# A change to a kernel

A Trainium2 kernel in Tile. Each change is traced through the code before it is run; then its result is given, and at the end why.

## The kernel

This version passes the check below. Lines that stand in the diff are not repeated here, as marked.

~~~python
# ... lines 1 to 3 stand in the diff
from concourse import mybir
from concourse.bass import ts
from concourse.masks import make_identity
from concourse._compat import with_exitstack
F32 = mybir.dt.float32
I32 = mybir.dt.int32
AF = mybir.ActivationFunctionType
# ... lines 11 to 16 stand in the diff
NH = 16
# ... lines 18 to 23 stand in the diff
    x, ctx_in, cond = a["x"], a["ctx_1024"], a["cond_1024"]
    B, N, _ = x.shape
    S = ctx_in.shape[1]
    NT = N // P
    MLP = a["L1_xcond_W_mlp1"].shape[1]
    MC = MLP // P
    const = ctx.enter_context(tc.tile_pool(name="const", bufs=1))
    xpool = ctx.enter_context(tc.tile_pool(name="xres", bufs=1))
    wpool = ctx.enter_context(tc.tile_pool(name="weights", bufs=5))
    rowp = ctx.enter_context(tc.tile_pool(name="rows", bufs=2))
    small = ctx.enter_context(tc.tile_pool(name="small", bufs=4))
    def load_w(name, u, rows=False, pool=wpool):
        t = pool.tile([P, KC, H], F32, tag="w", name=f"w_{name}_{u}")
        w = a[name]
        src = w[ts(u, H), :] if rows else w[:, ts(u, H)]
# ... lines 39 to 57 stand in the diff
        col_at[name] = n_cols
        n_cols += n
    bcol = const.tile([P, n_cols], F32, name="bcol")
    mod_q = const.tile([P, 8, B], F32, name="mod_q")
    mod_kv = const.tile([P, 8, B], F32, name="mod_kv")
    mod_l1 = const.tile([P, 24, B], F32, name="mod_l1")
    csT = const.tile([P, KC, B], F32, name="csT")
    gate_a = const.tile([B, H], F32, name="gate_a")
    gate_m = const.tile([B, H], F32, name="gate_m")
    def bias_cols(name, n=1, at=0):
        c = col_at[name] + at
        return bcol[:, c : c + n]
    def mod_unit(wname, bname, u, dst, psp, tag, gate=None, plus_one=False):
        w = load_w(wname, u)
        ps = psp.tile([P, H], F32, tag=tag, name=f"mod_ps_{wname}_{u}")
        if gate is not None:
            for k in range(KC):
                nc.tensor.matmul(
                    ps[:B, :], lhsT=csT[:, k, :], rhs=w[:, k, :],
                    start=(k == 0), stop=(k == KC - 1),
                )
            b_row = load_row(bname, u, "bv", parts=B)
            nc.vector.tensor_tensor(gate, ps[:B, :], b_row, ALU.add)
            return
        for j in range(KC):
            for k in range(KC):
                nc.tensor.matmul(
                    ps[:, j * B : (j + 1) * B], lhsT=w[:, k, ts(j, P)], rhs=csT[:, k, :],
                    start=(k == 0), stop=(k == KC - 1),
                )
        d = dst[:, KC * u : KC * (u + 1), :]
        nc.vector.tensor_tensor(
            d,
            ps[:, : KC * B].rearrange("p (j b) -> p j b", b=B),
            bias_cols(bname, KC, KC * u).unsqueeze(2).to_broadcast([P, KC, B]),
            ALU.add,
        )
        if plus_one:
            nc.vector.tensor_scalar(d, d, 1.0, None, ALU.add)
    xr = [None] * B
    with tc.tile_pool(name="setup", bufs=1) as sp, tc.tile_pool(
        name="setup_ps", bufs=2, space=PSUM
    ) as spp:
        c_sb = sp.tile([B, H], F32, name="c_sb")
        nc.sync.dma_start(out=c_sb, in_=cond)
        brow = sp.tile([n_cols, P], F32, name="brow")
        for name, n in col_names:
            at = col_at[name]
            nc.sync.dma_start(
                out=brow[at : at + n, :],
                in_=a[name][0 : n * P].rearrange("(c p) -> c p", p=P),
            )
        cs = sp.tile([B, H], F32, name="cs")
        nc.scalar.activation(cs, c_sb, AF.Silu)
# ... lines 112 to 117 stand in the diff
        nc.vector.tensor_copy(csT.rearrange("p k b -> p (k b)"), cp[:, : KC * B])
        mod_unit("L0_xcond_Wss_kv", "L0_xcond_bss_kv", 0, mod_kv, spp, "ps", plus_one=True)
        mod_unit("L0_xcond_Wss_kv", "L0_xcond_bss_kv", 1, mod_kv, spp, "ps")
        mod_unit("L0_xcond_Wss_q", "L0_xcond_bss_q", 0, mod_q, spp, "ps", plus_one=True)
        mod_unit("L0_xcond_Wss_q", "L0_xcond_bss_q", 1, mod_q, spp, "ps")
        for b in range(B):
            xr[b] = xpool.tile([P, NT, H], F32, name=f"x_{b}")
            nc.sync.dma_start(out=xr[b], in_=x[b].rearrange("(t p) d -> p t d", p=P))
            if b == 0:
                w_l0 = [load_w("L0_xcond_Wkv", 0), load_w("L0_xcond_Wkv", 1),
                        load_w("L0_xcond_Wq", 0), load_w("L0_xcond_Wp", 0)]
    def ln_stats(tiles, rows, eps, nm):
        n = len(tiles)
        mv = small.tile([P, NT, 2], F32, tag="mv", name=f"mv_{nm}")
        for i, t in enumerate(tiles):
            st = small.tile([P, 6], F32, tag="st", name=f"st_{nm}_{i}")
            nc.vector.bn_stats(st[:rows], t)
            nc.vector.bn_aggr(mv[:rows, i, :], st[:rows])
        v = small.tile([P, NT], F32, tag="ln_v", name=f"lnv_{nm}")
        y = small.tile([P, NT], F32, tag="ln_y", name=f"lny_{nm}")
        t = small.tile([P, NT], F32, tag="ln_t", name=f"lnt_{nm}")
        v, y, t = v[:rows, :n], y[:rows, :n], t[:rows, :n]
        nc.vector.tensor_scalar(v, mv[:rows, :n, 1], eps, None, ALU.add)
        nc.vector.tensor_scalar(
            y.bitcast(I32), v.bitcast(I32), -0.5, RSQRT_SEED, ALU.mult, ALU.add
        )
        nc.vector.tensor_scalar(v, v, -0.5, None, ALU.mult)
        for _ in range(4):
            nc.vector.tensor_tensor(t, y, y, ALU.mult)
            nc.vector.tensor_tensor(t, t, v, ALU.mult)
            nc.vector.scalar_tensor_tensor(y, t, 1.5, y, ALU.add, ALU.mult)
        return mv, y
    def normalise(dst, src, mv, y, i, rows):
# ... lines 151 to 163 stand in the diff
                nc.tensor.transpose(pt[:, ts(t, P)], xh[:, t, ts(k, P)], ident)
            o = pool.tile([P, N], F32, tag="xnT", bufs=bufs, name=f"xnT_{nm}{b}_{k}")
            if scale is None:
                nc.scalar.copy(o, pt)
            else:
                nc.scalar.activation(
# ... lines 170 to 186 stand in the diff
        if gate is not None:
            nc.gpsimd.tensor_tensor(tmp, tmp, gate, ALU.mult)
        nc.gpsimd.tensor_tensor(xr[b][:, t, :], xr[b][:, t, :], tmp, ALU.add)
    def gate_rows(gate, b, pool, psp, nm):
        ps = psp.tile([P, H], F32, tag="m", name=f"gate_ps_{nm}{b}")
        nc.tensor.matmul(ps, lhsT=sel[:, b, :], rhs=gate, start=True, stop=True)
# ... lines 193 to 281 stand in the diff
                    mx = small.tile([P, 2, NT], F32, tag="mx", name=f"mx_{nmf}_{i}")
                    nc.vector.tensor_reduce(mx, sv, AX.X, ALU.max)
                    p = work.tile([P, 2, NT, S], F32, tag="p", bufs=4, name=f"p_{nmf}_{i}")
                    nc.vector.tensor_tensor(
# ... lines 286 to 375 stand in the diff
                        sc[h // 2][:, h % 2, :],
                        lhsT=qT[ts(h, HD), ts(t, P)], rhs=kT[ts(h, HD), :],
                        start=True, stop=True,
                    )
                ps = []
# ... lines 381 to 410 stand in the diff
                            po[ts(h, HD), ts(t, P)],
                            lhsT=v[k][:, fc * P + h * HD : fc * P + (h + 1) * HD],
                            rhs=pTs[h // 2][:, h % 2, ts(k, P)],
# ... lines 414 to 453 stand in the diff
                dict(plus_one=False), dict(plus_one=True), dict(gate=gate_m),
# ... lines 455 to 471 stand in the diff
    with tc.tile_pool(name="mlp", bufs=2) as mlp, tc.tile_pool(
        name="mlp_w", bufs=MC // KC - 1
    ) as mlp_w, tc.tile_pool(
        name="ps_mlp", bufs=4, space=PSUM
    ) as ps_p:
        w_m2 += [
# ... lines 478 to 493 stand in the diff
                )
                hT.append(ht)
            g = gate_rows(gate_m, b, mlp, ps_p, "m")
            if b + 1 < B:
                xT = prelude(b + 1)
            for t in range(NT):
                py = ps_p.tile([P, H], F32, tag="m", name=f"y_ps_{b}_{t}")
                for j in range(MC):
                    nc.tensor.matmul(
                        py, lhsT=hT[j][:, ts(t, P)], rhs=w_m2[j // KC][:, j % KC, :],
                        start=(j == 0), stop=(j == MC - 1),
                    )
                add_residual(b, t, py, bo_row, g, mlp, "m")
                nc.sync.dma_start(out=out[b, ts(t, P), :], in_=xr[b][:, t, :])
_INS = [
    "x", "ctx_1024", "cond_1024",
    "L0_xcond_Wq", "L0_xcond_bq", "L0_xcond_Wkv", "L0_xcond_bkv", "L0_xcond_Wp", "L0_xcond_bp",
    "L0_xcond_Wss_q", "L0_xcond_bss_q", "L0_xcond_Wss_kv", "L0_xcond_bss_kv",
    "L1_xcond_W_mod", "L1_xcond_b_mod", "L1_xcond_W_qkv", "L1_xcond_b_qkv",
    "L1_xcond_W_proj", "L1_xcond_b_proj", "L1_xcond_W_qc", "L1_xcond_b_qc",
    "L1_xcond_W_kvc", "L1_xcond_b_kvc", "L1_xcond_W_cproj", "L1_xcond_b_cproj",
    "L1_xcond_W_mlp1", "L1_xcond_b_mlp1", "L1_xcond_W_mlp2", "L1_xcond_b_mlp2",
]
def kernel(**inputs):
    import numpy as _np
    import concourse.bacc as _bacc
    import concourse.tile as _tile
    from concourse import mybir as _mybir
    from concourse.bass_utils import run_bass_kernel_spmd as _run
    nc = _bacc.Bacc("TRN2", target_bir_lowering=False, num_devices=1)
    arrays, args = {}, {}
    for name in _INS:
        v = _np.ascontiguousarray(inputs[name])
        arrays[f"in_{name}_dram"] = v
        args[name] = nc.dram_tensor(
            f"in_{name}_dram", v.shape, _mybir.dt.from_np(v.dtype), kind="ExternalInput"
        ).ap()
    shape = arrays["in_x_dram"].shape
    out = nc.dram_tensor("out_0_dram", shape, _mybir.dt.float32, kind="ExternalOutput").ap()
    with _tile.TileContext(nc) as tc:
        tile_pixart_block(tc, args, out)
    r = _run(nc, [arrays], core_ids=[0])
    return r.results[0]["out_0_dram"]
~~~

## The check

Each version is built for the chip and then run in the instruction-level simulator with its race detector on. The run must end, and the outputs must be finite and agree with the reference within bounds. A version can fail by a data race, a semaphore race, a deadlock, NaN or inf, wrong values, a read of memory that it has not written, or a refusal by the build. The simulator fills memory that was never written with NaN and refuses most reads of bytes that still belong to an earlier tile. Tile gives a tile its slot at its first write; tiles of one tag take their slots in the order in which the code first writes them, while other ready work may be reordered; a deadlock over slots is found when the kernel is built.

## Change 1, to the kernel above

~~~diff
--- before.py
+++ after.py
@@ -1,3 +1,4 @@
+from collections import deque
 from contextlib import ExitStack
 import concourse.bass as bass
 import concourse.tile as tile
@@ -11,6 +12,7 @@
 ALU = mybir.AluOpType
 AX = mybir.AxisListType
 PSUM = bass.MemoryType.PSUM
+ENG = mybir.EngineType
 P = 128
 H = 512
 KC = H // P
@@ -18,6 +20,39 @@
 HD = H // NH
 SCALE = HD ** -0.5
 RSQRT_SEED = float(0x5F3759DF)
+class Filler:
+    def __init__(self):
+        self.q = deque()
+        self.done = set()
+        self.credit = 0.0
+    def add(self, key, gen):
+        self.q.append((key, gen))
+    def step(self):
+        while self.q:
+            key, gen = self.q[0]
+            try:
+                next(gen)
+                return True
+            except StopIteration:
+                self.done.add(key)
+                self.q.popleft()
+        return False
+    def pump(self, n):
+        self.credit += n
+        while self.credit >= 1.0:
+            self.credit -= 1.0
+            if not self.step():
+                self.credit = 0.0
+                return
+    def need(self, key):
+        while key not in self.done:
+            assert self.q, key
+            if not self.step():
+                break
+        assert key in self.done, key
+    def drain(self):
+        while self.step():
+            pass
 @with_exitstack
 def tile_pixart_block(ctx: ExitStack, tc: tile.TileContext, a: dict, out: bass.AP):
     nc = tc.nc
@@ -39,19 +74,17 @@
         nc.sync.dma_start(out=t, in_=src.rearrange("(k p) f -> p k f", p=P))
         return t
     def load_row(name, u, tag, parts=P):
-        t = rowp.tile([parts, H], F32, tag=tag, name=f"row_{name}_{u}")
+        t = rowp.tile([parts, H], F32, tag=tag, bufs=1 if tag == "bv" else 2, name=f"row_{name}_{u}")
         nc.sync.dma_start(out=t, in_=a[name][ts(u, H)].partition_broadcast(parts))
         return t
     ident = const.tile([P, P], F32, name="ident")
     make_identity(nc, ident)
     sel = const.tile([B, B, P], F32, name="sel")
     nc.vector.tensor_copy(sel, ident[:B, :B].unsqueeze(2).to_broadcast([B, B, P]))
-    sel4 = const.tile([4, 4, HD], F32, name="sel4")
-    nc.vector.tensor_copy(sel4, ident[:4, :4].unsqueeze(2).to_broadcast([4, 4, HD]))
     col_names = [
         ("L0_xcond_bss_q", 8), ("L0_xcond_bss_kv", 8), ("L1_xcond_b_mod", 24),
-        ("L0_xcond_bq", 4), ("L0_xcond_bkv", 4), ("L1_xcond_b_qkv", 8),
-        ("L1_xcond_b_qc", 4), ("L1_xcond_b_kvc", 4), ("L1_xcond_b_mlp1", MC),
+        ("L0_xcond_bq", 4), ("L0_xcond_bkv", 8), ("L1_xcond_b_qkv", 12),
+        ("L1_xcond_b_qc", 4), ("L1_xcond_b_kvc", 8), ("L1_xcond_b_mlp1", MC),
     ]
     col_at, n_cols = {}, 0
     for name, n in col_names:
@@ -112,6 +145,10 @@
         bp = spp.tile([P, H], F32, tag="ps", name="bcol_ps")
         nc.tensor.transpose(bp[:, :n_cols], brow, ident[:n_cols, :n_cols])
         nc.vector.tensor_copy(bcol, bp[:, :n_cols])
+        for name in ("L0_xcond_bq", "L1_xcond_b_qkv", "L1_xcond_b_qc"):
+            nc.vector.tensor_scalar(
+                bias_cols(name, KC), bias_cols(name, KC), SCALE, None, ALU.mult
+            )
         cp = spp.tile([P, H], F32, tag="ps", name="csT_ps")
         for k in range(KC):
             nc.tensor.transpose(cp[:, k * B : (k + 1) * B], cs[:, ts(k, P)], ident[:B, :B])
@@ -151,13 +188,12 @@
         nc.vector.tensor_scalar(
             dst, src, mv[:rows, i, 0:1], y[:, i : i + 1], ALU.subtract, ALU.mult
         )
-    def ln_T(b, eps, nm, pool, psp, scale=None, shift=None, bufs=6):
+    def ln_T(b, eps, nm, pool, psp, res, scale=None, shift=None, bufs=5):
         xb = xr[b]
         mv, y = ln_stats([xb[:, t, :] for t in range(NT)], P, eps, f"{nm}{b}")
         xh = pool.tile([P, NT, H], F32, tag="xh", bufs=1, name=f"xh_{nm}{b}")
         for t in range(NT):
             normalise(xh[:, t, :], xb[:, t, :], mv, y, t, P)
-        res = []
         for k in range(KC):
             pt = psp.tile([P, H], F32, tag="t", name=f"lnT_ps_{nm}{b}_{k}")
             for t in range(NT):
@@ -170,17 +206,22 @@
                     o, pt, AF.Identity, bias=shift[:, k, b : b + 1], scale=scale[:, k, b : b + 1]
                 )
             res.append(o)
-        return res
+            yield
     def mm_T(ps, w, j, xT):
         for k in range(KC):
             nc.tensor.matmul(
                 ps, lhsT=w[:, k, ts(j, P)], rhs=xT[k], start=(k == 0), stop=(k == KC - 1)
             )
+            yield
     def mm_N(ps, w, xT, cols):
         for k in range(KC):
             nc.tensor.matmul(
                 ps, lhsT=xT[k][:, cols], rhs=w[:, k, :], start=(k == 0), stop=(k == KC - 1)
             )
+            yield
+    def run(gen):
+        for _ in gen:
+            pass
     def add_residual(b, t, ps, b_row, gate, pool, nm):
         tmp = pool.tile([P, H], F32, tag="res", bufs=2, name=f"res_{nm}{b}_{t}")
         nc.vector.tensor_tensor(tmp, ps, b_row, ALU.add)
@@ -193,89 +234,85 @@
         g = pool.tile([P, H], F32, tag="gate", bufs=1, name=f"gate_{nm}{b}")
         nc.scalar.copy(g, ps)
         return g
-    with tc.tile_pool(name="work", bufs=2) as work, tc.tile_pool(
-        name="ps_s", bufs=2, space=PSUM
-    ) as ps_s, tc.tile_pool(name="ps_m", bufs=2, space=PSUM) as ps_m:
-        def finish_heads(o_ps, sums, nm):
-            rc = small.tile([P, NT, 4], F32, tag="rc", name=f"rc_{nm}")
-            nc.vector.reciprocal(rc, sums)
-            rt = ps_m.tile([P, H], F32, tag="t", name=f"rt_{nm}")
-            for t in range(NT):
-                nc.tensor.transpose(rt[:4, ts(t, P)], rc[:, t, :], ident)
-            rts = work.tile([4, H], F32, tag="rts", bufs=1, name=f"rts_{nm}")
-            nc.vector.tensor_copy(rts, rt[:4, :])
-            bc = ps_m.tile([P, H], F32, tag="m", name=f"bc_{nm}")
-            nc.tensor.matmul(
-                bc, lhsT=sel4.rearrange("k h d -> k (h d)"), rhs=rts, start=True, stop=True
-            )
-            o = work.tile([P, H], F32, tag="oT", bufs=5, name=f"oT_{nm}")
-            nc.scalar.copy(o, bc)
-            nc.vector.tensor_tensor(o, o_ps, o, ALU.mult)
-            return o
-        def cross_phase(nm, eps, w, names, modulated, between=None):
+    with tc.tile_pool(name="ps_s", bufs=2, space=PSUM) as ps_s, tc.tile_pool(
+        name="ps_m", bufs=2, space=PSUM
+    ) as ps_m:
+        def cross_phase(nm, eps, w, names, modulated, work, stack, between=None):
             w_k, w_v, w_q, w_o = w
-            bq, bkv, bv_row, bo_row = names
-            st = [None] * B
-            def prelude(b):
-                cx = work.tile([P, H], F32, tag="v", bufs=5, name=f"cx_{nm}{b}")[:S, :]
+            bq, bkv, bo_row = names
+            R = B * S
+            HB = R // 2
+            kT = work.tile([P, KC, R], F32, tag="ckT", bufs=1, name=f"ckT_{nm}")
+            vs = work.tile([S, B, H], F32, tag="cv", bufs=1, name=f"cv_{nm}")
+            prep = tc.alloc_tile_pool(name=f"prep_{nm}", bufs=2)
+            cT = prep.tile([P, KC, R], F32, tag="cT", bufs=1, name=f"cT_{nm}")
+            for b in range(B):
+                cx = prep.tile([S, H], F32, tag="cx", bufs=2, name=f"cx_{nm}{b}")
                 nc.sync.dma_start(out=cx, in_=ctx_in[b])
                 mv, y = ln_stats([cx], S, eps, f"c{nm}{b}")
                 normalise(cx, cx, mv, y, 0, S)
                 pt = ps_m.tile([P, H], F32, tag="t", name=f"cT_ps_{nm}{b}")
                 for k in range(KC):
                     nc.tensor.transpose(pt[:, ts(k, S)], cx[:, ts(k, P)], ident[:S, :S])
-                cT = work.tile([P, N], F32, tag="kT", bufs=3, name=f"cT_{nm}{b}")
-                cT = cT[:, : KC * S].rearrange("p (k s) -> p k s", s=S)
-                if modulated:
-                    for k in range(KC):
+                for k in range(KC):
+                    d = cT[:, k, ts(b, S)]
+                    if modulated:
                         nc.vector.tensor_scalar(
-                            cT[:, k, :], pt[:, ts(k, S)],
+                            d, pt[:, ts(k, S)],
                             mod_kv[:, k, b : b + 1], mod_kv[:, KC + k, b : b + 1],
                             ALU.mult, ALU.add,
                         )
-                else:
+                if not modulated:
                     nc.vector.tensor_copy(
-                        cT, pt[:, : KC * S].rearrange("p (k s) -> p k s", s=S)
-                    )
-                cTk = [cT[:, k, :] for k in range(KC)]
-                pk = ps_m.tile([P, H], F32, tag="m", name=f"kT_ps_{nm}{b}")
-                for j in range(KC):
-                    mm_T(pk[:, ts(j, S)], w_k, j, cTk)
-                kT = work.tile([P, N], F32, tag="kT", bufs=3, name=f"ckT_{nm}{b}")
-                kT = kT[:, : KC * S].rearrange("p (k s) -> p k s", s=S)
-                nc.vector.tensor_tensor(
-                    kT, pk[:, : KC * S].rearrange("p (k s) -> p k s", s=S),
-                    bias_cols(bkv, KC).unsqueeze(2).to_broadcast([P, KC, S]), ALU.add,
-                )
+                        cT[:, :, ts(b, S)], pt[:, : KC * S].rearrange("p (k s) -> p k s", s=S)
+                    )
                 pv = ps_m.tile([P, H], F32, tag="m", name=f"cv_ps_{nm}{b}")
-                mm_N(pv[:S, :], w_v, cTk, slice(0, S))
-                v = work.tile([P, H], F32, tag="v", bufs=5, name=f"cv_{nm}{b}")[:S, :]
-                nc.vector.tensor_tensor(v, pv[:S, :], bv_row[:S, :], ALU.add)
-                if modulated:
-                    xT = ln_T(b, eps, nm, work, ps_m, mod_q[:, 0:KC, :], mod_q[:, KC:, :])
-                else:
-                    xT = ln_T(b, eps, nm, work, ps_m)
-                st[b] = (kT, v, xT, [])
+                for k in range(KC):
+                    nc.tensor.matmul(
+                        pv[:S, :], lhsT=cT[:, k, ts(b, S)], rhs=w_v[:, k, :],
+                        start=(k == 0), stop=(k == KC - 1),
+                    )
+                nc.scalar.copy(vs[:, b, :], pv[:S, :])
+            for j in range(KC):
+                for g in range(2):
+                    pk = ps_m.tile([P, H], F32, tag="m", name=f"ckT_ps_{nm}{j}_{g}")
+                    for k in range(KC):
+                        nc.tensor.matmul(
+                            pk[:, :HB], lhsT=w_k[:, k, ts(j, P)], rhs=cT[:, k, ts(g, HB)],
+                            start=(k == 0), stop=(k == KC - 1),
+                        )
+                    nc.scalar.activation(
+                        kT[:, j, ts(g, HB)], pk[:, :HB], AF.Identity, bias=bias_cols(bkv, 1, j)
+                    )
+            prep.release()
+            work = stack.enter_context(tc.tile_pool(name=f"work_{nm}", bufs=2))
+            fill = Filler()
+            st = [dict(xT=[], q={}, o=[]) for _ in range(B)]
             def queries(b, fc):
                 pq = ps_m.tile([P, H], F32, tag="m", name=f"q_ps_{nm}{b}_{fc}")
-                mm_T(pq, w_q, fc, st[b][2])
+                yield from mm_T(pq, w_q, fc, st[b]["xT"])
                 qT = work.tile([P, N], F32, tag="qT", bufs=2, name=f"qT_{nm}{b}_{fc}")
-                nc.vector.tensor_scalar(
-                    qT, pq, bias_cols(bq, 1, fc), SCALE, ALU.add, ALU.mult
-                )
-                return qT
-            def scores(b, fc, qT):
+                nc.scalar.activation(
+                    qT, pq, AF.Identity, bias=bias_cols(bq, 1, fc), scale=SCALE
+                )
+                st[b]["q"][fc] = qT
+            def project(b, t):
+                pr = ps_m.tile([P, H], F32, tag="m", name=f"proj_ps_{nm}{b}_{t}")
+                yield from mm_N(pr, w_o, st[b]["o"], ts(t, P))
+                add_residual(b, t, pr, bo_row, None, work, nm)
+                if t == NT - 1 and between is not None:
+                    between(b)
+            def scores(b, fc):
                 nmf = f"{nm}{b}_{fc}"
-                kT = st[b][0]
+                qT = st[b]["q"].pop(fc)
                 sc = [ps_s.tile([P, 2, H], F32, tag="s", name=f"s_{nmf}_{i}") for i in range(2)]
                 for t in range(NT):
                     for h in range(4):
                         nc.tensor.matmul(
                             sc[h // 2][:, h % 2, ts(t, S)],
-                            lhsT=qT[ts(h, HD), ts(t, P)], rhs=kT[ts(h, HD), fc, :],
+                            lhsT=qT[ts(h, HD), ts(t, P)], rhs=kT[ts(h, HD), fc, ts(b, S)],
                             start=True, stop=True,
                         )
-                sums = small.tile([P, NT, 4], F32, tag="sums", name=f"sums_{nmf}")
                 ps = []
                 for i in range(2):
                     sv = sc[i][:, :, : NT * S].rearrange("p r (t s) -> p r t s", s=S)
@@ -286,90 +323,104 @@
                         p, sv, mx.unsqueeze(3).to_broadcast([P, 2, NT, S]), ALU.subtract
                     )
                     nc.scalar.activation(p, p, AF.Exp)
-                    nc.vector.tensor_reduce(
-                        sums[:, :, 2 * i : 2 * i + 2].rearrange("p t r -> p r t"),
-                        p, AX.X, ALU.add,
+                    sm = small.tile([P, 2, NT], F32, tag="sums", name=f"sm_{nmf}_{i}")
+                    nc.vector.tensor_reduce(sm, p, AX.X, ALU.add)
+                    nc.vector.reciprocal(sm, sm)
+                    nc.vector.tensor_tensor(
+                        p, p, sm.unsqueeze(3).to_broadcast([P, 2, NT, S]), ALU.mult
                     )
                     ps.append(p)
-                return ps, sums
-            def outputs(b, fc, ps, sums):
+                return ps
+            def outputs(b, fc, ps):
                 nmf = f"{nm}{b}_{fc}"
                 pTs = []
-                for i in range(2):
-                    pT = work.tile([P, 2, H], F32, tag="pT", bufs=2, name=f"pT_{nmf}_{i}")
-                    for r in range(2):
-                        pp = ps_m.tile([P, H], F32, tag="t", name=f"pT_ps_{nmf}_{i}_{r}")
-                        for t in range(NT):
-                            nc.tensor.transpose(pp[:S, ts(t, P)], ps[i][:, r, t, :], ident)
-                        nc.scalar.copy(pT[:S, r, :], pp[:S, :])
-                    pTs.append(pT)
+                for h in range(4):
+                    if h % 2 == 0:
+                        pTs.append(
+                            work.tile([S, 2, H], F32, tag="pT", bufs=2, name=f"pT_{nmf}_{h}")
+                        )
+                    pp = ps_m.tile([P, H], F32, tag="t", name=f"pT_ps_{nmf}_{h}")
+                    for t in range(NT):
+                        nc.tensor.transpose(pp[:S, ts(t, P)], ps[h // 2][:, h % 2, t, :], ident)
+                    nc.scalar.copy(pTs[-1][:, h % 2, :], pp[:S, :])
+                    fill.pump(1)
                 po = ps_m.tile([P, H], F32, tag="m", name=f"o_ps_{nmf}")
-                v = st[b][1]
                 for h in range(4):
                     nc.tensor.matmul(
                         po[ts(h, HD), :],
-                        lhsT=v[:, fc * P + h * HD : fc * P + (h + 1) * HD],
-                        rhs=pTs[h // 2][:S, h % 2, :],
+                        lhsT=vs[:, b, fc * P + h * HD : fc * P + (h + 1) * HD],
+                        rhs=pTs[h // 2][:, h % 2, :],
                         start=True, stop=True,
                     )
-                st[b][3].append(finish_heads(po, sums, nmf))
-            def tail(b):
-                for t in range(NT):
-                    pr = ps_m.tile([P, H], F32, tag="m", name=f"proj_ps_{nm}{b}_{t}")
-                    mm_N(pr, w_o, st[b][3], ts(t, P))
-                    add_residual(b, t, pr, bo_row, None, work, nm)
-                st[b] = None
-                if between is not None:
-                    between(b)
+                o = work.tile([P, H], F32, tag="oT", bufs=5, name=f"oT_{nmf}")
+                nc.vector.tensor_scalar(o, po, bias_cols(bkv, 1, KC + fc), None, ALU.add)
+                st[b]["o"].append(o)
+            def prelude(b):
+                if modulated:
+                    return ln_T(
+                        b, eps, nm, work, ps_m, st[b]["xT"], mod_q[:, 0:KC, :], mod_q[:, KC:, :]
+                    )
+                return ln_T(b, eps, nm, work, ps_m, st[b]["xT"])
             units = [(b, fc) for b in range(B) for fc in range(KC)]
-            prelude(0)
-            qT, before = queries(0, 0), None
+            run(prelude(0))
+            run(queries(0, 0))
+            fill.done.add(("q", 0, 0))
+            before = None
             for n, (b, fc) in enumerate(units):
-                now = (b, fc, *scores(b, fc, qT))
+                fill.need(("q", b, fc))
+                now = (b, fc, scores(b, fc))
                 if n + 1 < len(units):
-                    if fc == KC - 1:
-                        prelude(b + 1)
-                    qT = queries(*units[n + 1])
+                    fill.add(("q", *units[n + 1]), queries(*units[n + 1]))
+                if fc == 2 and b + 1 < B:
+                    fill.add(("ln", b + 1), prelude(b + 1))
                 if before is not None:
                     outputs(*before)
-                    if fc == 0:
-                        tail(b - 1)
+                if b > 0:
+                    fill.add(("o", b - 1, fc), project(b - 1, fc))
+                fill.pump(4)
                 before = now
+            fill.drain()
             outputs(*before)
-            tail(B - 1)
-        def self_phase(w, bv_row, bo_row):
+            for t in range(NT):
+                run(project(B - 1, t))
+        def self_phase(w, bo_row, work):
             w_q, w_k, w_v, w_o = w
-            st = [None] * B
+            fill = Filler()
+            st = [dict(xT=[], v=[], o=[], qk={}) for _ in range(B)]
             def prelude(b):
-                xT = ln_T(
-                    b, 1e-6, "a", work, ps_m, mod_l1[:, KC : 2 * KC, :], mod_l1[:, 0:KC, :]
-                )
-                st[b] = (xT, [], [])
-            def values(b):
-                xT, v, _ = st[b]
-                for t in range(NT):
-                    pv = ps_m.tile([P, H], F32, tag="m", name=f"v_ps_{b}_{t}")
-                    mm_N(pv, w_v, xT, ts(t, P))
-                    vt = work.tile([P, H], F32, tag="v", bufs=5, name=f"v_{b}_{t}")
-                    nc.vector.tensor_tensor(vt, pv, bv_row, ALU.add)
-                    v.append(vt)
+                return ln_T(
+                    b, 1e-6, "a", work, ps_m, st[b]["xT"],
+                    mod_l1[:, KC : 2 * KC, :], mod_l1[:, 0:KC, :],
+                )
+            def values(b, t):
+                pv = ps_m.tile([P, H], F32, tag="m", name=f"v_ps_{b}_{t}")
+                yield from mm_N(pv, w_v, st[b]["xT"], ts(t, P))
+                vt = work.tile([P, H], F32, tag="v", bufs=8, name=f"v_{b}_{t}")
+                nc.scalar.copy(vt, pv)
+                st[b]["v"].append(vt)
             def queries_keys(b, fc):
-                xT = st[b][0]
                 pq = ps_m.tile([P, H], F32, tag="m", name=f"q_ps_a{b}_{fc}")
-                mm_T(pq, w_q, fc, xT)
+                yield from mm_T(pq, w_q, fc, st[b]["xT"])
                 qT = work.tile([P, N], F32, tag="qT", bufs=2, name=f"qT_a{b}_{fc}")
-                nc.vector.tensor_scalar(
-                    qT, pq, bias_cols("L1_xcond_b_qkv", 1, fc), SCALE, ALU.add, ALU.mult
+                nc.scalar.activation(
+                    qT, pq, AF.Identity, bias=bias_cols("L1_xcond_b_qkv", 1, fc), scale=SCALE
                 )
                 pk = ps_m.tile([P, H], F32, tag="m", name=f"k_ps_a{b}_{fc}")
-                mm_T(pk, w_k, fc, xT)
-                kT = work.tile([P, N], F32, tag="kT", bufs=3, name=f"kT_a{b}_{fc}")
-                nc.vector.tensor_scalar(
-                    kT, pk, bias_cols("L1_xcond_b_qkv", 1, KC + fc), None, ALU.add
-                )
-                return qT, kT
-            def scores(b, fc, t, qT, kT, sums):
+                yield from mm_T(pk, w_k, fc, st[b]["xT"])
+                kT = work.tile([P, N], F32, tag="kT", bufs=2, name=f"kT_a{b}_{fc}")
+                nc.scalar.activation(
+                    kT, pk, AF.Identity, bias=bias_cols("L1_xcond_b_qkv", 1, KC + fc)
+                )
+                st[b]["qk"][fc] = (qT, kT)
+            def project(b, t):
+                if t == 0:
+                    st[b]["g"] = gate_rows(gate_a, b, work, ps_m, "a")
+                pr = ps_m.tile([P, H], F32, tag="m", name=f"proj_ps_a{b}_{t}")
+                yield from mm_N(pr, w_o, st[b]["o"], ts(t, P))
+                add_residual(b, t, pr, bo_row, st[b]["g"], work, "a")
+            def scores(b, fc, t):
                 nmt = f"a{b}_{fc}_{t}"
+                qT, kT = st[b]["qk"][fc]
                 sc = [ps_s.tile([P, 2, H], F32, tag="s", name=f"s_{nmt}_{i}") for i in range(2)]
                 for h in range(4):
                     nc.tensor.matmul(
@@ -381,30 +432,37 @@
                 for i in range(2):
                     mx = small.tile([P, 2], F32, tag="nmx", name=f"nmx_{nmt}_{i}")
                     nc.vector.tensor_reduce(mx, sc[i], AX.X, ALU.max, negate=True)
+                    sm = small.tile([P, 2], F32, tag="sums", name=f"sm_{nmt}_{i}")
                     p = work.tile([P, 2, H], F32, tag="p", bufs=4, name=f"p_{nmt}_{i}")
                     for r in range(2):
-                        h = 2 * i + r
                         nc.scalar.activation(
                             p[:, r, :], sc[i][:, r, :], AF.Exp, bias=mx[:, r : r + 1],
-                            accum_out=sums[:, t, h : h + 1],
+                            accum_out=sm[:, r : r + 1],
+                        )
+                    nc.vector.reciprocal(sm, sm)
+                    for r in range(2):
+                        nc.vector.tensor_scalar(
+                            p[:, r, :], p[:, r, :], sm[:, r : r + 1], None, ALU.mult
                         )
                     ps.append(p)
                 return ps
-            def outputs(b, fc, t, ps, po, sums):
+            def outputs(b, fc, t, ps, po):
                 nmt = f"a{b}_{fc}_{t}"
-                v = st[b][1]
+                v = st[b]["v"]
                 pTs = []
-                for i in range(2):
-                    pT = work.tile([P, 2, H], F32, tag="pT", bufs=2, name=f"pT_{nmt}_{i}")
-                    for r in range(2):
-                        pp = ps_m.tile([P, H], F32, tag="t", name=f"pT_ps_{nmt}_{i}_{r}")
-                        for k in range(NT):
-                            nc.tensor.transpose(pp[:, ts(k, P)], ps[i][:, r, ts(k, P)], ident)
-                        if r == 0 and t % 2 == 0:
-                            nc.scalar.copy(pT[:, r, :], pp)
-                        else:
-                            nc.vector.tensor_copy(pT[:, r, :], pp)
-                    pTs.append(pT)
+                for h in range(4):
+                    if h % 2 == 0:
+                        pTs.append(
+                            work.tile([P, 2, H], F32, tag="pT", bufs=3, name=f"pT_{nmt}_{h}")
+                        )
+                    pp = ps_m.tile([P, H], F32, tag="t", name=f"pT_ps_{nmt}_{h}")
+                    for k in range(NT):
+                        nc.tensor.transpose(pp[:, ts(k, P)], ps[h // 2][:, h % 2, ts(k, P)], ident)
+                    if h % 2 == 0:
+                        nc.scalar.copy(pTs[-1][:, 0, :], pp)
+                    else:
+                        nc.vector.tensor_copy(pTs[-1][:, 1, :], pp)
+                    fill.pump(1.0625)
                 for k in range(NT):
                     for h in range(4):
                         nc.tensor.matmul(
@@ -414,40 +472,52 @@
                             start=(k == 0), stop=(k == NT - 1),
                         )
                 if t == NT - 1:
-                    st[b][2].append(finish_heads(po, sums, f"a{b}_{fc}"))
-            def tail(b):
-                g = gate_rows(gate_a, b, work, ps_m, "a")
-                for t in range(NT):
-                    pr = ps_m.tile([P, H], F32, tag="m", name=f"proj_ps_a{b}_{t}")
-                    mm_N(pr, w_o, st[b][2], ts(t, P))
-                    add_residual(b, t, pr, bo_row, g, work, "a")
-                st[b] = None
-            prelude(0)
-            nxt, before = queries_keys(0, 0), None
+                    o = work.tile([P, H], F32, tag="oT", bufs=5, name=f"oT_a{b}_{fc}")
+                    nc.vector.tensor_scalar(
+                        o, po, bias_cols("L1_xcond_b_qkv", 1, 2 * KC + fc), None, ALU.add
+                    )
+                    st[b]["o"].append(o)
+            def queue(b, fc):
+                if fc < KC - 1:
+                    fill.add(("qk", b, fc + 1), queries_keys(b, fc + 1))
+                    if fc == 2 and b + 1 < B:
+                        fill.add(("ln", b + 1), prelude(b + 1))
+                elif b + 1 < B:
+                    fill.add(("qk", b + 1, 0), queries_keys(b + 1, 0))
+                if fc < 2 and b > 0:
+                    for t in (2 * fc, 2 * fc + 1):
+                        fill.add(("o", b - 1, t), project(b - 1, t))
+                if fc == 2 and b + 1 < B:
+                    fill.add(("v", b + 1, 0), values(b + 1, 0))
+                if fc == 3 and b + 1 < B:
+                    for t in (1, 2, 3):
+                        fill.add(("v", b + 1, t), values(b + 1, t))
+            run(prelude(0))
+            run(queries_keys(0, 0))
+            for t in range(NT):
+                run(values(0, t))
+                fill.done.add(("v", 0, t))
+            fill.done.add(("qk", 0, 0))
+            before = None
             for b in range(B):
                 for fc in range(KC):
-                    qT, kT = nxt
-                    sums = small.tile([P, NT, 4], F32, tag="sums", name=f"sums_a{b}_{fc}")
+                    queue(b, fc)
                     po = None
                     for t in range(NT):
-                        ps = scores(b, fc, t, qT, kT, sums)
-                        if t == NT - 2:
-                            if fc + 1 < KC:
-                                nxt = queries_keys(b, fc + 1)
-                            elif b + 1 < B:
-                                prelude(b + 1)
-                                nxt = queries_keys(b + 1, 0)
+                        if t == 0:
+                            fill.need(("qk", b, fc))
+                        ps = scores(b, fc, t)
                         if before is not None:
+                            if before[:3] == (b, 0, 0):
+                                fill.need(("v", b, NT - 1))
                             outputs(*before)
-                        if fc == 0 and t == 0:
-                            values(b)
-                            if b > 0:
-                                tail(b - 1)
                         if t == 0:
                             po = ps_m.tile([P, H], F32, tag="m", name=f"o_ps_a{b}_{fc}")
-                        before = (b, fc, t, ps, po, sums)
+                        before = (b, fc, t, ps, po)
+            fill.drain()
             outputs(*before)
-            tail(B - 1)
+            for t in range(NT):
+                run(project(B - 1, t))
         def later_modulation(b):
             args = [
                 dict(plus_one=False), dict(plus_one=True), dict(gate=gate_a),
@@ -455,17 +525,21 @@
             ]
             if b < len(args):
                 mod_unit("L1_xcond_W_mod", "L1_xcond_b_mod", b, mod_l1, ps_m, "m", **args[b])
-        rows = load_row("L0_xcond_bkv", 1, "bv"), load_row("L0_xcond_bp", 0, "bo")
-        cross_phase(
-            "x", 1e-5, w_l0, ("L0_xcond_bq", "L0_xcond_bkv", *rows), True, later_modulation
-        )
-        w_l1 = [load_w("L1_xcond_W_qkv", u) for u in range(3)] + [load_w("L1_xcond_W_proj", 0)]
-        rows = load_row("L1_xcond_b_qkv", 2, "bv"), load_row("L1_xcond_b_proj", 0, "bo")
-        self_phase(w_l1, *rows)
-        w_c = [load_w("L1_xcond_W_kvc", 0), load_w("L1_xcond_W_kvc", 1),
-               load_w("L1_xcond_W_qc", 0), load_w("L1_xcond_W_cproj", 0)]
-        rows = load_row("L1_xcond_b_kvc", 1, "bv"), load_row("L1_xcond_b_cproj", 0, "bo")
-        cross_phase("c", 1e-6, w_c, ("L1_xcond_b_qc", "L1_xcond_b_kvc", *rows), False)
+        with tc.tile_pool(name="kv_x", bufs=1) as kv, ExitStack() as stack:
+            stack.enter_context(tc.manual_schedule(engines={ENG.PE}))
+            bo = load_row("L0_xcond_bp", 0, "bo")
+            names = ("L0_xcond_bq", "L0_xcond_bkv", bo)
+            cross_phase("x", 1e-5, w_l0, names, True, kv, stack, later_modulation)
+        with tc.tile_pool(name="work_a", bufs=2) as work, tc.manual_schedule(engines={ENG.PE}):
+            w_l1 = [load_w("L1_xcond_W_qkv", u) for u in range(3)] + [load_w("L1_xcond_W_proj", 0)]
+            self_phase(w_l1, load_row("L1_xcond_b_proj", 0, "bo"), work)
+        with tc.tile_pool(name="kv_c", bufs=1) as kv, ExitStack() as stack:
+            stack.enter_context(tc.manual_schedule(engines={ENG.PE}))
+            w_c = [load_w("L1_xcond_W_kvc", 0), load_w("L1_xcond_W_kvc", 1),
+                   load_w("L1_xcond_W_qc", 0), load_w("L1_xcond_W_cproj", 0)]
+            bo = load_row("L1_xcond_b_cproj", 0, "bo")
+            names = ("L1_xcond_b_qc", "L1_xcond_b_kvc", bo)
+            cross_phase("c", 1e-6, w_c, names, False, kv, stack)
         w_m1 = [load_w("L1_xcond_W_mlp1", u) for u in range(MC // KC)]
     w_m2 = [load_w("L1_xcond_W_mlp2", 0, rows=True)]
     bo_row = load_row("L1_xcond_b_mlp2", 0, "bo")
@@ -478,16 +552,18 @@
             load_w("L1_xcond_W_mlp2", u, rows=True, pool=mlp_w) for u in range(1, MC // KC)
         ]
         def prelude(b):
-            return ln_T(
-                b, 1e-6, "m", mlp, ps_p,
+            res = []
+            run(ln_T(
+                b, 1e-6, "m", mlp, ps_p, res,
                 mod_l1[:, 4 * KC : 5 * KC, :], mod_l1[:, 3 * KC : 4 * KC, :], bufs=4,
-            )
+            ))
+            return res
         xT = prelude(0)
         for b in range(B):
             hT = []
             for j in range(MC):
                 ph = ps_p.tile([P, H], F32, tag="m", name=f"h_ps_{b}_{j}")
-                mm_T(ph, w_m1[j // KC], j % KC, xT)
+                run(mm_T(ph, w_m1[j // KC], j % KC, xT))
                 ht = mlp.tile([P, N], F32, tag="hT", bufs=MC + 1, name=f"hT_{b}_{j}")
                 nc.scalar.activation(
                     ht, ph, AF.Gelu_apprx_tanh, bias=bias_cols("L1_xcond_b_mlp1", 1, j)
~~~

### Trace

**Step 1. Hunks in order.**
- Imports, `ENG`, `Filler`: a FIFO of generators that decides the emission order of PE work.
- `load_row`: tag "bv" goes to one slot. `sel4` goes. `col_names` grows.
- Setup: three query bias groups in `bcol` are multiplied by SCALE.
- `ln_T`, `mm_T`, `mm_N` become generators; "xnT" goes to 5 slots; `run` is added.
- Cross phase: new `ckT`, `cv`, a `prep` pool, then a `work` pool; `queries`, `project`, `prelude` go through the filler; V bias is added on `oT` (5 slots).
- Self phase: the same scheme; "v" 8 slots, "pT" 3, "kT" 2.
- Phase calls: one pool per phase, PE in `manual_schedule`.
- MLP: `run(...)` wrappers.

**Step 2. Bias columns.** The columns count 8+8+24+4+8+12+4+8+MC. The later `hT` loop and `mlp_w` use MC; with MC = 16 this is 92, which fits the 128 partitions of `brow`. Queries become SCALE·x + SCALE·b through `activation(..., bias, scale=SCALE)`, since the Trainium skill's ScalarE page gives func(scale·in + bias). The scaling follows `tensor_copy(bcol, ...)` in code and touches only the first KC columns of each name. The V bias is added after normalisation, where rows of p sum to 1. Feature fc·P + h·HD + d sits on partition h·HD + d, so column `KC + fc` (or `2 * KC + fc`) is the right one. This closes.

**Step 3. SBUF space.** B is not printed. `later_modulation` needs six calls, so B is at least 6; B = 8 is taken for the sum. const is 512 + 4096 + 368 + 256 + 256 + 768 + 128 + 2048 + 2048 = 10480. xres is 65536, weights 40960, rows 6144, small about 8 tags × 4 × 32 = 1024. The base is 124144.
The self phase adds xh 8192, xnT 10240, qT 4096, kT 4096, p 16384, pT 12288, v 16384, oT 10240, res 4096, gate 2048 = 88064. The total is 212208 against about 208 KiB. It fits narrowly. The cross phase is 185584 + 256·S, which fits for S up to about 106; S is not printed. PSUM is 4 banks for "s" plus 2 "m" and 2 "t", eight in all.

**Step 4. Self phase filler.** Each fc after the first gives 16 pumps of 1.0625, thus 17 steps. The demand for b > 0 is 16, 16, 16, 20, and the backlog at the ends of fc 0..3 is 2, 1, 0, 3. Is `project(b-1, 0)` reached before the fourth `o` is appended? At (b,0), t=0 the pumps in `outputs(b-1,3,3)` take the 3 leftover value steps and one of `queries_keys(b,1)`, so it is not.
The "oT" tag has 5 slots. o(b,0) is the fifth. o(b,1) is written in `outputs(b,1,3)`, whose first pump emits the single leftover matmul of `project(b-1,3)`. So the four old tiles have all their readers before that write. Tag "m" holds `po` and one filler tile. The phase closes.

**Step 5. Cross phase, steps per iteration.** Each iteration after the first pumps 4 inside `outputs(*before)` and then `fill.pump(4)`. `project(b-1, fc)` is added between the two, one per fc. A generator's code after its last yield runs only at the following step.
- (0,2): q(0,3) 4 steps, ln(1) 4 steps.
- (0,3): q(1,0) 4 steps, then the queue is empty.
- (1,0): q(1,1); `outputs(0,3)` appends the fourth o of b=0; project(0,0).
- (1,1): q(1,2); `outputs(1,0)`; project(0,1).
- (1,2): q(1,3); `outputs(1,1)`; then ln(2) if B > 2.
- (1,3): project(0,2) 4 steps; `outputs(1,2)`; then q(2,0), with project(0,3) behind it.
The o list has 4 entries when project(0,0) starts, so indexing is sound. q(b,3) precedes ln(b+1), so the "xnT" slots free in time.

**Step 6. Do 5 "oT" slots suffice here?** The write is
`o = work.tile([P, H], F32, tag="oT", bufs=5, name=f"oT_{nmf}")`.
The readers are `yield from mm_N(pr, w_o, st[b]["o"], ts(t, P))`, where every t reads all four o tiles through `xT[k][:, cols]`. So o(0,0..3) stay live until the matmuls of project(0,3).
- After (1,0): 4 live.
- (1,1): o(1,0) is the fifth.
- (1,2): o(1,1) is the sixth. project(0,2) and project(0,3) have not been emitted.
So `tensor_scalar(o, po, ...)` for o(1,1) cannot get a slot until project(0,3) has run. Unlike the self phase, which queues two projections per fc in fc 0 and 1, this phase spreads them over all four.

**Step 7. Can PE still reach project(0,3)?** po(1,1) is a "m" tile of `ps_m`, which has 2 slots. Its only reader is the blocked write, so it keeps its slot. The following "m" tiles, in code order, are:
- pr(0,2), in the other slot. Its `add_residual` stands later in code, but the read of `pr` in it is DVE work that may run once ready, so the slot can return.
- po(1,2), in `outputs(1,2)`. It takes that slot. Its reader writes o(1,2), which comes after o(1,1) in tag "oT" and is blocked too.
- pq(2,0), the next "m" tile. Both slots are now held by po(1,1) and po(1,2).
project(0,3) needs its own "m" tile, later again. Were B only 2, pr(0,3) itself would be the tile finding no slot.
The cycle is: o(1,1) waits for project(0,3); project(0,3) stands behind pq(2,0) in PE order and in tag order; pq(2,0) waits for po(1,1); po(1,1) waits for the write of o(1,1).
Reordering ready DVE or ACT work frees nothing, because the "m" first writes keep code order and `manual_schedule(engines={ENG.PE})` appears to fix PE order as well.

**Step 8. Remaining places.** `prep.release()` comes before the new `work` pool, and `ckT` and `cv` live in `kv`, outside both. The two kT halves of HB columns cover R when B is even. "p" has 4 slots for 2 + 2 live tiles. "bv" is used only for gate rows, one at a time. The MLP runs its generators at once, and `res` is filled before it is returned. No earlier fault shows.

**Step 9. Weighing.** Values and indices hold, and the space sum is tight but fits on the assumed shapes. The sixth live "oT" tile in the first cross phase blocks on every schedule, and both "m" banks then fill. A scheduler that assigns slots should find no way to go on while building. A space refusal is the lesser alternative, from unprinted S or from padding. The forecast is a deadlock over slots at build.

Verdict before the run: it deadlocks (chance of passing: 4 in 100).

### Result

The version deadlocked.

~~~text
DeadlockException: Deadlock detected!
Tile row_L1_xcond_b_mod_5_3582 (needed by I-3583, InstDMACopy from kernel.py::78) is waiting for a slot of tag 'bv' of pool 'rows' (bufs=1); all of that tag's slots are held by row_L1_xcond_b_mod_2_2331.
Tile row_L1_xcond_b_cproj_0_13998 (needed by I-13999, InstDMACopy from kernel.py::78) is waiting for a slot of tag 'bo' of pool 'rows' (bufs=2); all of that tag's slots are held by row_L0_xcond_bp_0_235, row_L1_xcond_b_proj_0_3933.
Tile w_L1_xcond_W_mod_3_2734 (needed by I-2735, InstDMACopy from kernel.py::74) is waiting for a slot of tag 'w' of pool 'weights' (bufs=5); all of that tag's slots are held by w_L0_xcond_Wp_0_206, w_L0_xcond_Wq_0_204, w_L1_xcond_W_mod_0_1483, w_L1_xcond_W_mod_1_1903, w_L1_xcond_W_mod_2_2324.
Tile oT_x1_1_1261 (needed by I-1262, InstTensorScalarPtr from kernel.py::356) is waiting for a slot of tag 'oT' of pool 'work_x' (bufs=5); all of that tag's slots are held by oT_x0_0_801, oT_x0_1_877, oT_x0_2_1017, oT_x0_3_1093, oT_x1_0_1177.
Tile xh_x4_2137 (needed by I-2138, InstTensorScalarPtr from kernel.py::188) is waiting for a slot of tag 'xh' of pool 'work_x' (bufs=1); all of that tag's slots are held by xh_x3_1716.
Tile mv_a0_3935 (needed by I-3938, InstBNStatsAggregate from kernel.py::172) is waiting for a slot of tag 'mv' of pool 'small' (bufs=4); all of that tag's slots are held by mv_x4_2106, mv_x5_2516, mv_x6_2936, mv_x7_3357.
Tile q_ps_x2_0_1406 (needed by I-1407, InstMatmult from kernel.py::212) is waiting for a slot of tag 'm' of pool 'ps_m' (bufs=2); all of that tag's slots are held by o_ps_x1_1_1256, o_ps_x1_2_1396.
If the tiles on a line above must be live at the same time, raise bufs= for their tag or give some of them another tag.
  line 609, in kernel: with _tile.TileContext(nc) as tc:
~~~

## Trying a fix

Steps 6 and 7 found this: oT_x1_1 waits while oT_x0_0 to oT_x0_3 and oT_x1_0 hold "oT"; q_ps_x2_0 waits behind o_ps_x1_1 and o_ps_x1_2. One `project` per `fc` retires the old tiles too late; all four must precede `outputs(b, 1)`.

~~~diff
--- before.py
+++ after.py
@@ -376,6 +376,7 @@
                 if before is not None:
                     outputs(*before)
-                if b > 0:
-                    fill.add(("o", b - 1, fc), project(b - 1, fc))
+                if b > 0 and fc == 0:
+                    for t in range(NT):
+                        fill.add(("o", b - 1, t), project(b - 1, t))
                 fill.pump(4)
                 before = now
~~~

At (b,0) four projections queue after the fourth `o` exists. Pumps emit project(b-1,0..2) by the end of (b,1); `fill.need(("q", b, 2))` emits the fourth before `outputs(b, 1)`, so five slots suffice and "m" holds one filler tile beside `po`. q(b,3) still precedes ln(b+1). No SBUF is added. Numerical faults or a second slot cycle in the self phase, hidden so far, remain the risk; its recount closes, so passing is likely. Chance of passing: 84 in 100.

The patched version passed the check.

The pass confirms that queueing four projections at fc 0 cures this fault; no chip ran the patched version. "all four must precede `outputs(b, 1)`" is too strong: `o(b,1)` needs only `o(b-1,0)` freed, and the k = 0 matmul of `project(b-1,3)` is its last reader. The patch gives up the one-projection-per-fc spread: `project(b-1,3)` now goes before `scores(b, 2)` in PE order.

## Why change 1 failed

The build rule under "The check" decides the case: a slot is given at first write, in the code's order within a tag, so a write whose slot waits on a reader emitted behind it can leave the build no way on.

Before the change, `tail(b - 1)` ran whole at `fc == 0`, right after the last `outputs` of `b - 1`. The old `o` tiles thus had all their readers before any new one was written.

On a chip. The build stops while the instructions are being ordered, so no program exists and nothing reaches a chip.

The trace in hindsight. The forecast was right; steps 6 and 7 decided it. Recounting step 5 gives the same order.

Step 4 is false for the last b: "The demand for b > 0 is 16, 16, 16, 20". There it is 16, 16, 8, 0, because `b + 1 < B` fails, and the backlog after fc 3 is 0, not 3; this only lightens the load there. Step 6 overstates one wait: o(1,1) cannot get a slot "until project(0,3) has run", yet the first matmul of project(0,3) would already free o(0,0).

Step 3 assumed B = 8. The message bears this out, since `mv_a0` is the next "mv" tile after `mv_x7`. MC = 16 was assumed too, and S stayed unprinted. Step 7 guessed that `manual_schedule` fixes PE order; the message fits this. The patched version passed with the self phase and every slot count as change 1 left them, which settles the space and self-phase doubts for the check.

To carry over. When work is deferred through a filler queue, count the tiles of each tag that stay live until their last deferred reader is emitted, and check that this reader does not itself stand behind a tile, in PSUM or in SBUF, that waits for a slot which only the blocked write can free.
